# A change to a kernel

A Trainium2 kernel in Tile for eight cores. Each change is traced through the code before it is run; then its result is given, and at the end why.

## The inputs

From the reference program:

~~~python
kernel_name = 'mk_adj_preln_d2_adj_512_3db684'
~~~

The reference program's inputs, by name, type and shape, before any split over the cores:

~~~text
x: bfloat16 [4096, 512]
adj: bfloat16 [4096, 4096]
L0_gnn_W: bfloat16 [8, 512, 64]
L0_gnn_a_origin: bfloat16 [8, 64]
L0_gnn_a_dst: bfloat16 [8, 64]
L1_gnn_Wks: bfloat16 [8, 512, 64]
L1_gnn_Wqs: bfloat16 [8, 512, 64]
L1_gnn_Wvs: bfloat16 [8, 512, 64]
L1_gnn_Wo: bfloat16 [8, 64, 512]
~~~

## The kernel

This version passes the check below.

~~~python
from contextlib import ExitStack
import concourse.bass as bass
from concourse import mybir
from concourse.masks import make_identity
from concourse.replica_groups import CoreAddress, get_dma_mask_from_physical, logical_to_physical_core_id
BF = mybir.dt.bfloat16
F32 = mybir.dt.float32
U32 = mybir.dt.uint32
I32 = mybir.dt.int32
ALU = mybir.AluOpType
ACT = mybir.ActivationFunctionType
AX = mybir.AxisListType
ENG = mybir.EngineType
GROUPS = [list(range(8))]
ROUND = 12582912.0
LIMIT = 1e25
NT = 4
START = ((0, 4, 6), (0, 4, 6), (0, 0, 6), (0, 0, 5))
NS = (9, 8, 8, 8)
OFF = (0, NS[0], NS[0] + NS[1], NS[0] + NS[1] + NS[2])
NSUM = sum(NS)
PARTS = ((0, 16), (16, 24), (24, 32))
AW = 130
KVW = 512 + 8 * 65
def input_shard_spec():
    return {}
def kernel(tc, ins, outs):
    nc = tc.nc
    x, adj, out = ins["x"], ins["adj"], outs[0]
    W0, a_dst = ins["L0_gnn_W"], ins["L0_gnn_a_dst"]
    Wk, Wq, Wv, Wo = (ins["L1_gnn_" + n] for n in ("Wks", "Wqs", "Wvs", "Wo"))
    pid = nc.sync.partition_id()
    adjTd = [nc.dram_tensor(f"adjTd{t}", [4097, AW], BF) for t in range(NT)]
    kvd = nc.dram_tensor("kvd", [4097, KVW], BF)
    outd = nc.dram_tensor("outd", [NT - 1, 8, 128, 512], BF)
    outl = [nc.dram_tensor(f"outl{v}", [8, 128, 258 - 2 * v], BF) for v in range(2)]
    nc.scalar.preload_act_table_set("natural_log_exp_and_others")
    flag_pool = tc.sbuf_pool(name="flag", bufs=1)
    fp = flag_pool.__enter__()
    okall = fp.tile([1, 8, 2], BF, name="okall")
    nc.gpsimd.memset(okall[:], 1.0)
    bad = fp.tile([1, 1], I32, name="bad")
    with tc.sbuf_pool(name="keep", bufs=1) as kp, tc.sbuf_pool(name="work", bufs=2) as wp, \
            tc.psum_pool(name="ps", bufs=2) as pp, tc.manual_schedule(engines={ENG.SP, ENG.Pool}), ExitStack() as ctx:
        xt = kp.tile([128, NT, 512], BF, name="xt")
        nc.sync.dma_start(out=xt[:], in_=x[:].rearrange("(k t c) f -> c k t f", t=NT, c=8)[bass.ds(pid, 1)])
        ab = kp.tile([128, 8, 64], BF, name="ab")
        nc.scalar.dma_start(out=ab[:], in_=a_dst[:].rearrange('h d -> (h d)').unsqueeze(0).to_broadcast([128, 512]))
        w0 = kp.tile([128, 8, 4, 64], BF, name="w0")
        nc.sync.dma_start(out=w0[:], in_=W0[:].rearrange("h (p k) d -> p h k d", k=4))
        zrow = kp.tile([1, KVW], BF, name="zrow")
        nc.vector.memset(zrow[:], 0.0)
        nc.sync.dma_start(out=kvd[0:1, :], in_=zrow[:])
        for t in range(NT):
            nc.scalar.dma_start(out=adjTd[t][0:1, :], in_=zrow[:, 0:AW])
        ident = kp.tile([128, AW], BF, name="ident")
        nc.vector.memset(ident[:, 128:AW], 1.0)
        make_identity(nc, ident[:, 0:128])
        idn = ident[:, 0:128]
        eps = kp.tile([128, 1], F32, name="eps")
        nc.vector.memset(eps[:], 1e-5)
        early = tc.sbuf_pool(name="early", bufs=1)
        ep = early.__enter__()
        adjn = ep.tile([128, NT, 4096], BF, name="adjn")
        av = adj[:].rearrange("(k t c) j -> c k t j", t=NT, c=8)
        for t in range(NT):
            nc.sync.dma_start(out=adjn[:, t, :], in_=av[bass.ds(pid, 1), :, t, :])
        diag = kp.tile([128, NT], BF, name="diag")
        a = adj[:]
        nc.sync.dma_start(out=diag[:], in_=bass.AP(a.tensor, a.offset + pid * 4097, [[32 * 4097, 128], [8 * 4097, NT], [1, 1]]))
        rden = kp.tile([128, 2, NT, 8], F32, name="rden")
        okv = kp.tile([128, 3 + NT], F32, name="okv")
        G = kp.tile([128, NT, 2, 260], BF, name="G")
        Gall = [kp.tile([128, 8, 2, 260], BF, name=f"Gall{t}") for t in range(NT)]
        KV = kp.tile([128, NT, KVW], BF, name="KV")
        adjT = kp.tile([128, NT, 32, AW], BF, name="adjT")
        x1 = kp.tile([128, NT, 512], F32, name="x1")
        QT = kp.tile([128, 4, 512], BF, name="QT")
        masks = kp.tile([128, NSUM, AW], BF, name="masks")
        idx_m = kp.tile([128, NSUM], I32, name="idx_m")
        idx_kv = kp.tile([128, NSUM], I32, name="idx_kv")
        tri = ep.tile([128, 128], BF, name="tri")
        nc.gpsimd.memset(tri[:], 1.0)
        nc.gpsimd.affine_select(out=tri[:], in_=tri[:], pattern=[[1, 128]], compare_op=ALU.is_gt, fill=0.0, base=0, channel_multiplier=-1)
        slots = ep.tile([128, max(NS)], BF, name="slots")
        nc.gpsimd.iota(slots[:], pattern=[[1, max(NS)]], base=0, channel_multiplier=0, allow_small_or_imprecise_dtypes=True)
        iok = ep.tile([128, 1], F32, name="iok")
        nc.gpsimd.iota(iok[:], pattern=[[0, 1]], base=0, channel_multiplier=1, allow_small_or_imprecise_dtypes=True)
        ikt = ep.tile([128, 32], BF, name="ikt")
        nc.gpsimd.iota(ikt[:], pattern=[[1, 32]], base=1, channel_multiplier=0, allow_small_or_imprecise_dtypes=True)
        onesm = kp.tile([128, 128], BF, name="onesm")
        nc.gpsimd.memset(onesm[:], 1.0)
        ioa = ep.tile([128, 128, 32], BF, name="ioa")
        nc.gpsimd.iota(ioa[:], pattern=[[1, 128], [0, 32]], base=0, channel_multiplier=0, allow_small_or_imprecise_dtypes=True)
        onesf = ep.tile([128, 32], F32, name="onesf")
        nc.gpsimd.memset(onesf[:], 1.0)
        nc.gpsimd.memset(KV[:, :, 512:].rearrange("p t (h e) -> p t h e", e=65)[:, :, :, 64:65], 1.0)
        cc_cm = tc.collective(
            replica_groups=GROUPS,
            shared_outs=[g[:] for g in Gall] + [kvd[:], outd[:], outl[0][:], outl[1][:]],
            sems=3 * NT + 1,
        )
        cc = cc_cm.__enter__()
        def ln_stats(srcs, order=None):
            n = len(srcs)
            mv = wp.tile([128, n, 2], F32, name="mv")
            for i, s in enumerate(srcs):
                st = wp.tile([128, 6], F32, name="st")
                nc.vector.bn_stats(out=st[:], in_=s)
                nc.vector.bn_aggr(out=mv[:, i, :], in_=st[:])
            rs = wp.tile([128, n, 2], F32, name="rs")
            o = nc.scalar.activation(rs[:, :, 0], mv[:, :, 1], ACT.Ln, bias=eps[:])
            if order is not None:
                behind(o, order)
            last_op["rs"] = nc.scalar.activation(rs[:, :, 0], rs[:, :, 0], ACT.Exp, scale=-0.5)
            nc.vector.scalar_tensor_tensor(out=rs[:, :, 1], in0=mv[:, :, 0], scalar=-1.0, in1=rs[:, :, 0], op0=ALU.mult, op1=ALU.mult)
            return rs
        last_op = {}
        def behind(later, *earlier):
            for e in earlier:
                tc.add_manual_dep(later.ins, e.ins.name, mybir.DependencyInfo(mybir.DependencyClass.NoSync, mybir.DependencyReason.DATA), reason="order")
        def scaled(src, rs):
            hn = wp.tile([128, 512], BF, name="hn")
            last_op["hn"] = nc.vector.tensor_scalar(out=hn[:], in0=src, scalar1=rs[:, 0:1], scalar2=rs[:, 1:2], op0=ALU.mult, op1=ALU.add)
            return hn
        def norm_T(hn, hT):
            pt = pp.tile([128, 4, 128], BF, name="pt", tag="tr")
            hv = hn[:].rearrange("q (i k) -> q k i", k=4)
            for k in range(4):
                nc.tensor.transpose(pt[:, k, :], hv[:, k, :], idn)
            nc.scalar.activation(hT, pt[:], ACT.Relu)
        def warm(n, lhsT, rhs):
            pw = pp.tile([128, 512], F32, name="pw", tag="tr")
            for _ in range(n):
                nc.tensor.matmul(pw[:], lhsT, rhs, start=True, stop=True)
        warm(10, xt[:, 0, 0:128], xt[:, 0, :])
        rs0 = ln_stats([xt[:, t, :] for t in range(NT)])
        wtmp = wp.tile([128, 8, 4, 64], BF, name="wtmp", bufs=1)
        nc.vector.tensor_tensor(out=wtmp[:], in0=w0[:], in1=ab[:].unsqueeze(2).to_broadcast([128, 8, 4, 64]), op=ALU.mult)
        wa = kp.tile([128, 4, 8], BF, name="wa")
        waf = wp.tile([128, 8, 4], F32, name="waf", bufs=1)
        nc.vector.tensor_reduce(out=waf[:], in_=wtmp[:], op=ALU.add, axis=AX.X)
        nc.vector.tensor_copy(wa[:], waf[:].rearrange("p h k -> p k h"))
        for t in range(NT):
            hT0 = wp.tile([128, 4, 128], BF, name="hT0")
            norm_T(scaled(xt[:, t, :], rs0[:, t, :]), hT0[:])
            pt8 = pp.tile([128, 1, 8], F32, name="pt8", tag="tr")
            for k in range(4):
                nc.tensor.matmul(pt8[:, 0, 0:8], hT0[:, k, :], wa[:, k, :], start=(k == 0), stop=(k == 3))
            pm = pp.tile([128, 8, 64], F32, name="pm", tag="tr")
            for k in range(4):
                nc.tensor.matmul(pm[:], hT0[:, k, :], w0[:, :, k, :], start=(k == 0), stop=(k == 3))
            gv = G[:, t, :, :].rearrange("p b (h e) -> p (b h) e", e=65)
            nc.scalar.activation(gv[:, :, 64], pt8[:, 0, 0:8], ACT.Exp)
            nc.vector.tensor_tensor(out=gv[:, :, 0:64], in0=pm[:], in1=gv[:, :, 64:65].to_broadcast([128, 8, 64]), op=ALU.mult)
            n = cc.remote_dma_broadcast_einops(Gall[t][:].rearrange("p R b f -> p R (b f)"), G[:, t, :, :].rearrange("p b f -> p (b f)"), remote_sem=cc.sems[t], repeat="R p f -> S p R f")
            cc.wait_inc(cc.sems[t], n, acquire=[Gall[t][:]])
        wk = kp.tile([128, 8, 4, 64], BF, name="wk")
        wqp = kp.tile([128, 4, 8, 64], BF, name="wqp")
        wv = kp.tile([128, 8, 4, 64], BF, name="wv")
        wo = kp.tile([128, 4, 512], BF, name="wo")
        weights = (
            (wk, Wk[:].rearrange("h (p k) d -> p h k d", k=4)), (wv, Wv[:].rearrange("h (p k) d -> p h k d", k=4)),
            (wqp, Wq[:].rearrange("h (p k) d -> p k h d", k=4)), (wo, Wo[:].rearrange("(p two) d o -> (two d) p o", two=2)))
        a4 = adjn[:].rearrange("q t (k kt) -> q t kt k", kt=32)
        EVAC = ("sv", "sv", "ssv", "s")
        lists = [dict() for _ in range(NT)]
        def transpose_adj(t, g0=0, g1=6):
            for g in range(g0, g1):
                k0 = 6 * g
                nk = min(6, 32 - k0)
                spare = t < 3 and g % 3 == 2
                pt = pp.tile([128, 2, 512], F32, name="pta", tag="acc2" if spare else "s", bufs=1 if spare else 2)
                for u in range(nk):
                    nc.tensor.matmul(pt[:, u // 3, (u % 3) * AW:(u % 3 + 1) * AW], a4[:, t, k0 + u, :], ident[:], start=True, stop=True)
                if nk == 6:
                    src = pt[:, :, 0:3 * AW]
                    dst = adjT[:, t, k0:k0 + 6, :].rearrange("p (b u) q -> p b (u q)", b=2)
                else:
                    src = pt[:, 0, 0:nk * AW]
                    dst = adjT[:, t, k0:k0 + nk, :].rearrange("p u q -> p (u q)")
                e = EVAC[t][g % len(EVAC[t])]
                if e == "s":
                    nc.scalar.copy(dst, src)
                else:
                    (nc.vector if e == "v" else nc.gpsimd).tensor_copy(dst, src)
        def store_adj(t):
            nc.sync.dma_start(out=adjTd[t][1:, :].rearrange("(k kt) q -> k kt q", kt=32), in_=adjT[:, t, :, :])
        def load_weight(n):
            nc.sync.dma_start(out=weights[n][0][:], in_=weights[n][1])
        def list_counts(t):
            L = lists[t]
            fl = L["fl"] = ep.tile([128, 32], F32, name="fl", bufs=2)
            nc.vector.tensor_scalar(out=fl[:], in0=adjT[:, t, :, 128], scalar1=1.0, scalar2=None, op0=ALU.min)
            inc = L["inc"] = ep.tile([128, 32], F32, name="inc", bufs=2)
            tot = ep.tile([128, 3], BF, name="tot", bufs=2)
            for u, (a, b) in enumerate(PARTS):
                nc.vector.tensor_tensor_scan(out=inc[:, a:b], data0=onesf[:, a:b], data1=fl[:, a:b], initial=0.0, op0=ALU.mult, op1=ALU.add)
                nc.vector.tensor_copy(tot[:, u:u + 1], inc[:, b - 1:b])
            pb = pp.tile([128, 6], F32, name="pb", tag="tr")
            nc.tensor.matmul(pb[:, 0:3], tri[:], tot[:], start=True, stop=True)
            nc.tensor.matmul(pb[:, 3:6], onesm[:], tot[:], start=True, stop=True)
            base = L["base"] = ep.tile([128, 6], F32, name="base", bufs=2)
            nc.vector.tensor_copy(base[:], pb[:])
            for u in range(2):
                nc.vector.tensor_scalar(out=base[:, 3 + u:4 + u], in0=base[:, 3 + u:4 + u], scalar1=128.0 * START[t][u + 1], scalar2=None, op0=ALU.max)
                nc.vector.tensor_tensor(out=base[:, u + 1:u + 2], in0=base[:, u + 1:u + 2], in1=base[:, 3 + u:4 + u], op=ALU.add)
                nc.vector.tensor_tensor(out=base[:, 4 + u:5 + u], in0=base[:, 4 + u:5 + u], in1=base[:, 3 + u:4 + u], op=ALU.add)
            nc.vector.tensor_scalar(out=okv[:, 3 + t:4 + t], in0=base[:, 5:6], scalar1=128.0 * NS[t], scalar2=None, op0=ALU.is_le)
        def list_slots(t, order=None):
            L = lists[t]
            fl, inc, base = L["fl"], L["inc"], L["base"]
            pos = ep.tile([128, 32], F32, name="pos", bufs=2)
            for u, (a, b) in enumerate(PARTS):
                o = nc.vector.scalar_tensor_tensor(out=pos[:, a:b], in0=inc[:, a:b], scalar=base[:, u:u + 1], in1=fl[:, a:b], op0=ALU.add, op1=ALU.mult)
                if order is not None:
                    behind(o, order)
            nc.vector.tensor_scalar(out=pos[:], in0=pos[:], scalar1=-1.0, scalar2=None, op0=ALU.add)
            hi = ep.tile([128, 32], F32, name="hi", bufs=2)
            nc.vector.tensor_scalar(out=hi[:], in0=pos[:], scalar1=-63.75, scalar2=1.0 / 128, op0=ALU.add, op1=ALU.mult)
            nc.vector.tensor_scalar(out=hi[:], in0=hi[:], scalar1=ROUND, scalar2=-ROUND, op0=ALU.add, op1=ALU.add)
            lo = ep.tile([128, 32], BF, name="lo", bufs=2)
            nc.vector.scalar_tensor_tensor(out=lo[:], in0=hi[:], scalar=-128.0, in1=pos[:], op0=ALU.mult, op1=ALU.add)
            hib = ep.tile([128, 32], BF, name="hib", bufs=2)
            nc.vector.tensor_copy(hib[:], hi[:])
            ns = NS[t]
            oneh = ep.tile([128, 32, max(NS)], BF, name="oneh", bufs=2)
            nc.vector.tensor_tensor(out=oneh[:, :, 0:ns], in0=hib[:].unsqueeze(2).to_broadcast([128, 32, ns]),
                                    in1=slots[:, 0:ns].unsqueeze(1).to_broadcast([128, 32, ns]), op=ALU.is_equal)
            rhs = L["rhs"] = ep.tile([128, 32, 2, max(NS)], BF, name="rhs", bufs=2)
            nc.vector.tensor_scalar(out=rhs[:, :, 0, 0:ns], in0=oneh[:, :, 0:ns], scalar1=iok[:], scalar2=None, op0=ALU.mult)
            nc.vector.tensor_tensor(out=rhs[:, :, 1, 0:ns], in0=oneh[:, :, 0:ns], in1=ikt[:].unsqueeze(2).to_broadcast([128, 32, ns]), op=ALU.mult)
            oh = L["oh"] = ep.tile([128, 128, 32], BF, name="oh", bufs=2)
            nc.vector.tensor_tensor(out=oh[:], in0=lo[:].unsqueeze(1).to_broadcast([128, 128, 32]), in1=ioa[:], op=ALU.is_equal)
        def list_keys(t):
            ns, oh, rhs = NS[t], lists[t]["oh"], lists[t]["rhs"]
            pl = pp.tile([128, 2, max(NS)], F32, name="pl", tag="tr")
            for kt in range(32):
                nc.tensor.matmul(pl[:, :, 0:ns], oh[:, :, kt], rhs[:, kt, :, 0:ns], start=(kt == 0), stop=(kt == 31))
            li = ep.tile([128, max(NS)], F32, name="li", bufs=2)
            nc.vector.tensor_copy(li[:, 0:ns], pl[:, 1, 0:ns])
            c = slice(OFF[t], OFF[t] + ns)
            nc.vector.scalar_tensor_tensor(out=idx_m[:, c], in0=pl[:, 0, 0:ns], scalar=32.0, in1=li[:, 0:ns], op0=ALU.mult, op1=ALU.add)
            nc.vector.scalar_tensor_tensor(out=li[:, 0:ns], in0=li[:, 0:ns], scalar=128.0, in1=pl[:, 0, 0:ns], op0=ALU.mult, op1=ALU.add)
            nc.vector.tensor_scalar(out=idx_kv[:, c], in0=li[:, 0:ns], scalar1=-127.0, scalar2=0.0, op0=ALU.add, op1=ALU.max)
        def gather_masks(t, c0=0, c1=None):
            for c in range(c0, NS[t] if c1 is None else c1):
                i = OFF[t] + c
                nc.gpsimd.indirect_dma_start(
                    out=masks[:, i, :], out_offset=None, in_=adjTd[t][:],
                    in_offset=bass.IndirectOffsetOnAxis(ap=idx_m[:, i:i + 1].bitcast(U32), axis=0))
        accs, hTs = {}, {}
        def aggregate(t, k0, k1):
            if k0 == 0:
                accs[t] = pp.tile([128, 2, 512], F32, name="acc", tag="s" if t % 2 else "acc2", bufs=2 if t % 2 else 1)
            for kt in range(k0, k1):
                l = adjT[:, t, kt, 0:128]
                g = Gall[kt // 8]
                for u in range(2):
                    nc.tensor.matmul(accs[t][:, u, 0:260], l, g[:, kt % 8, u, :], start=(kt == 0), stop=(kt == 31))
        def residual(t, order=None):
            acc = accs.pop(t)
            rd = rden[:, 0, t, :]
            av = acc[:, :, 0:260].rearrange("p b (h e) -> p b h e", e=65)
            nc.vector.reciprocal(rd.rearrange("p (b h) -> p b h", b=2), av[:, :, :, 64])
            x1t = x1[:, t, :]
            nc.vector.tensor_tensor(out=x1t.rearrange("p (b h d) -> p b h d", b=2, h=4), in0=av[:, :, :, 0:64],
                                    in1=rd.rearrange("p (b h) -> p b h", b=2).unsqueeze(3).to_broadcast([128, 2, 4, 64]), op=ALU.mult)
            nc.vector.tensor_tensor(out=x1t, in0=x1t, in1=xt[:, t, :], op=ALU.add)
            return scaled(x1t, ln_stats([x1t], order)[:, 0, :])
        def normed(t, hn):
            hTs[t] = wp.tile([128, 4, 128], BF, name="hT", bufs=3)
            norm_T(hn, hTs[t][:])
        def project_kv(t):
            hT = hTs[t]
            pkv = pp.tile([128, 2, 512], F32, name="pkv", tag="s")
            for u, w in enumerate((wk, wv)):
                for k in range(4):
                    nc.tensor.matmul(pkv[:, u, :], hT[:, k, :], w[:, :, k, :], start=(k == 0), stop=(k == 3))
            nc.scalar.copy(KV[:, t, 0:512], pkv[:, 0, :])
            nc.vector.tensor_copy(KV[:, t, 512:].rearrange("p (h e) -> p h e", e=65)[:, :, 0:64], pkv[:, 1, :].rearrange("p (h d) -> p h d", h=8))
            dst = kvd[1 + 1024 * t:1025 + 1024 * t, :].rearrange("(R p) f -> R p f", R=8)
            n = cc.remote_dma_broadcast_einops(dst, KV[:, t, :], remote_sem=cc.sems[NT + t], repeat="R p f -> S R p f")
            cc.wait_inc(cc.sems[NT + t], n, acquire=[dst])
        def project_q(t):
            hT = hTs.pop(t)
            pq = pp.tile([128, 4, 128], F32, name="pq", tag="tr")
            for p in range(4):
                for k in range(4):
                    nc.tensor.matmul(pq[:, p, :], wqp[:, k, 2 * p:2 * p + 2, :].rearrange("p h d -> p (h d)"), hT[:, k, :], start=(k == 0), stop=(k == 3))
            nc.scalar.copy(QT[:, :, t * 128:(t + 1) * 128], pq[:])
        order = tc.manual_schedule(engines={ENG.PE})
        order.__enter__()
        transpose_adj(0)
        transpose_adj(1)
        store_adj(1)
        store_adj(0)
        list_counts(0)
        list_slots(0)
        transpose_adj(2)
        store_adj(2)
        for n in range(4):
            load_weight(n)
        list_counts(1)
        transpose_adj(3, 0, 2)
        list_slots(1)
        for g in range(2, 6):
            aggregate(0, 2 * g - 4, 2 * g - 2)
            transpose_adj(3, g, g + 1)
        store_adj(3)
        list_keys(0)
        gather_masks(0)
        list_counts(2)
        aggregate(0, 8, 20)
        list_slots(2)
        list_keys(1)
        gather_masks(1)
        list_counts(3)
        aggregate(0, 20, 32)
        hn = residual(0)
        list_slots(3, last_op["hn"])
        aggregate(1, 0, 6)
        list_keys(2)
        aggregate(1, 6, 15)
        normed(0, hn)
        aggregate(1, 15, 19)
        project_kv(0)
        project_q(0)
        gather_masks(2)
        aggregate(1, 19, 24)
        list_keys(3)
        aggregate(1, 24, 32)
        early.__exit__(None, None, None)
        hn = residual(1)
        aggregate(2, 0, 15)
        normed(1, hn)
        aggregate(2, 15, 19)
        project_kv(1)
        aggregate(2, 19, 32)
        outv = out[:].rearrange("(k t r) f -> t r k f", t=NT, r=8)
        def send(cc, t, pieces):
            for arm in tc.SwitchCoreId([ENG.Pool, ENG.SP], n=128):
                lead = arm.logical - arm.logical % 8
                phys = [logical_to_physical_core_id(lead + r, arm.node_id_4) for r in range(8)]
                root = CoreAddress.from_physical(phys[0])
                engines = [get_dma_mask_from_physical(p, phys[0]) for p in phys]
                me = arm.logical % 8
                for Y, dst, sem, _ in pieces:
                    cc.remote_dma(dst[me], Y[:], remote_sem=sem, pid=root.pnc, routing_id=root.rid, dma_engine_mask=engines[me])
                if me == 0:
                    for _, dst, sem, o in pieces:
                        cc.wait_inc(sem, sum(m.bit_count() for m in engines), acquire=[dst])
                        nc.sync.dma_start(out=o, in_=dst[:, :, 0:o.shape[-1]])
                        if dst.shape[-1] == 258:
                            nc.sync.dma_start(out=okall[:], in_=dst[:, 0:1, 256:258].rearrange("r p f -> p r f"))
        seq = [(t, c) for t, c0, c1 in ((0, 0, 4), (1, 0, 6), (2, 0, 8), (1, 6, 8), (0, 4, 9), (3, 0, 8)) for c in range(c0, c1)]
        N = len(seq)
        AHEAD = 11
        ap_ = ctx.enter_context(tc.sbuf_pool(name="att", bufs=3))
        gp = ctx.enter_context(tc.sbuf_pool(name="gat", bufs=AHEAD + 5))
        ends = {max(i for i in range(N) if seq[i][0] == t): t for t in range(NT)}
        kvs, kTs, Pms, avs, os_, Ys = {}, {}, {}, {}, {}, {}
        part = [wp.tile([128, 2, 260], F32, name=f"part{t}", bufs=1) for t in range(2)]
        def slot(i):
            return OFF[seq[i][0]] + seq[i][1]
        def gather(i):
            kvs[i] = gp.tile([128, KVW], BF, name="kv")
            nc.gpsimd.indirect_dma_start(
                out=kvs[i][:], out_offset=None, in_=kvd[0:1 + 128 * PARTS[max(u for u in range(3) if seq[i][1] >= START[seq[i][0]][u])][1], :],
                in_offset=bass.IndirectOffsetOnAxis(ap=idx_kv[:, slot(i):slot(i) + 1].bitcast(U32), axis=0))
        def keys(i):
            pt = pp.tile([128, 4, 128], BF, name="ptk", tag="tr")
            for p in range(4):
                nc.tensor.transpose(pt[:, p, :], kvs[i][:, p * 128:(p + 1) * 128], idn)
            kTs[i] = ap_.tile([128, 4, 128], BF, name="kT")
            o = (nc.scalar.copy if i < 5 else nc.vector.tensor_copy)(kTs[i][:], pt[:])
            last_op["kT"] = o
            if i == 2:
                behind(o, last_op["rs"])
        def scores(i):
            t = seq[i][0]
            kT = kTs.pop(i)
            s = pp.tile([128, 2, 4, 128], F32, name="s", tag="s")
            for p in range(4):
                for u in range(2):
                    nc.tensor.matmul(s[:, u, p, :], kT[64 * u:64 * u + 64, p, :], QT[64 * u:64 * u + 64, p, t * 128:(t + 1) * 128], start=True, stop=True)
            if i == N - 1:
                P = ap_.tile([128, 2, 4, 128], BF, name="P")
                Pms[i] = ap_.tile([128, 2, 4, 128], BF, name="Pm", bufs=5)
                for c in range(0, 4, 2):
                    nc.scalar.activation(P[:, :, c:c + 2, :], s[:, :, c:c + 2, :], ACT.Exp, scale=0.125)
                    nc.vector.tensor_tensor(out=Pms[i][:, :, c:c + 2, :], in0=P[:, :, c:c + 2, :],
                                            in1=masks[:, slot(i), 0:128].unsqueeze(1).unsqueeze(1).to_broadcast([128, 2, 2, 128]), op=ALU.mult)
                return
            P = ap_.tile([128, 8, 128], BF, name="P")
            nc.scalar.activation(P[:], s[:].rearrange("k u p q -> k (u p) q"), ACT.Exp, scale=0.125)
            Pms[i] = ap_.tile([128, 2, 4, 128], BF, name="Pm", bufs=5)
            nc.vector.tensor_tensor(out=Pms[i][:].rearrange("k u p q -> k (u p) q"), in0=P[:],
                                    in1=masks[:, slot(i), 0:128].unsqueeze(1).to_broadcast([128, 8, 128]), op=ALU.mult)
        def first(i):
            return i == 0 or (seq[i - 1][0] != seq[i][0])
        def last(i):
            return i == N - 1 or (seq[i + 1][0] != seq[i][0])
        def values(i):
            t = seq[i][0]
            if first(i):
                avs[t] = pp.tile([128, 2, 512], F32, name="av", tag="acc2", bufs=1)
            accv = avs[t][:, :, 0:260].rearrange("p b (h e) -> p b h e", e=65)
            Pm, kv = Pms.pop(i), kvs.pop(i)
            for h in range(8):
                nc.tensor.matmul(accv[:, h // 4, h % 4, :], Pm[:, h % 2, h // 2, :], kv[:, 512 + 65 * h:577 + 65 * h],
                                 start=(first(i) and h % 4 == 0), stop=last(i), skip_group_check=True)
            if last(i) and i not in ends:
                nc.scalar.copy(part[t][:], avs.pop(t)[:, :, 0:260])
        def norm(t):
            acc = avs.pop(t)
            sums = ap_.tile([128, 2, 260], F32, name="sums", bufs=2)
            if t < 2:
                nc.vector.tensor_tensor(out=sums[:], in0=acc[:, :, 0:260], in1=part[t][:], op=ALU.add)
            else:
                nc.scalar.copy(sums[:], acc[:, :, 0:260])
            sv = sums[:].rearrange("p b (h e) -> p (b h) e", e=65)
            rd = rden[:, 1, t, :]
            nc.vector.reciprocal(rd, sv[:, :, 64])
            os_[t] = ap_.tile([128, 8, 64], BF, name="o", bufs=2)
            nc.vector.tensor_tensor(out=os_[t][:], in0=sv[:, :, 0:64], in1=rd.unsqueeze(2).to_broadcast([128, 8, 64]), op=ALU.mult)
        def within(out1, v, shape):
            ge = wp.tile(shape, F32, name="ge")
            nc.vector.tensor_scalar(out=ge[:], in0=v, scalar1=1.0 / LIMIT, scalar2=None, op0=ALU.is_ge)
            nc.vector.scalar_tensor_tensor(out=ge[:], in0=v, scalar=LIMIT, in1=ge[:], op0=ALU.is_le, op1=ALU.mult)
            nc.vector.tensor_reduce(out=out1, in_=ge[:], op=ALU.min, axis=AX.XY if len(shape) == 3 else AX.X)
        def check_early():
            ge = wp.tile([128, NT, 8], F32, name="geg")
            nc.vector.tensor_scalar(out=ge[:], in0=G[:].rearrange("p t b (h e) -> p t (b h) e", e=65)[:, :, :, 64], scalar1=LIMIT, scalar2=None, op0=ALU.is_le)
            nc.vector.tensor_reduce(out=okv[:, 0:1], in_=ge[:], op=ALU.min, axis=AX.XY)
            within(okv[:, 1:2], rden[:].rearrange("p l t h -> p (l t h)")[:, 0:64 - 8], [128, 64 - 8])
            dg = wp.tile([128, NT], F32, name="dg")
            nc.vector.tensor_scalar(out=dg[:], in0=diag[:], scalar1=1.0, scalar2=None, op0=ALU.is_equal)
            nc.vector.tensor_reduce(out=okv[:, 2:3], in_=dg[:], op=ALU.min, axis=AX.X)
            nc.vector.tensor_reduce(out=okv[:, 0:1], in_=okv[:], op=ALU.min, axis=AX.X)
        def busy(n):
            if "py" not in state:
                state["py"] = [pp.tile([128, 2, 512], F32, name=f"pyl{v}", tag="s") for v in range(2)]
            for _ in range(n):
                nc.tensor.matmul(state["py"][0][:, 1, :], QT[:, 0, 0:128], QT[:, 0, :], start=True, stop=True)
        def finish(t):
            acc = avs.pop(t)
            py = state["py"]
            oT = ap_.tile([128, 4, 128], BF, name="oT", bufs=2)
            nc.vector.reciprocal(rden[:, 1, t, :].rearrange("p (b h) -> p b h", b=2), acc[:, :, 0:260].rearrange("p b (h e) -> p b h e", e=65)[:, :, :, 64])
            for u in range(2):
                sv = acc[:, u, 0:260].rearrange("p (h e) -> p h e", e=65)
                rd = rden[:, 1, t, 4 * u:4 * u + 4]
                o = ap_.tile([128, 4, 64], BF, name="ol", bufs=2)
                nc.vector.tensor_tensor(out=o[:], in0=sv[:, :, 0:64], in1=rd.unsqueeze(2).to_broadcast([128, 4, 64]), op=ALU.mult)
                pt = pp.tile([128, 2, 128], BF, name="ptl", tag="tr")
                of = o[:].rearrange("q h d -> q (h d)")
                for p in range(2):
                    nc.tensor.transpose(pt[:, p, :], of[:, p * 128:(p + 1) * 128], idn)
                nc.scalar.copy(oT[:, 2 * u:2 * u + 2, :], pt[:])
            within(okv[:, 1:2], rden[:, 1, t, :], [128, 8])
            fl = ap_.tile([128, 1], BF, name="flag", bufs=1)
            nc.vector.tensor_tensor(out=fl[:], in0=okv[:, 0:1], in1=okv[:, 1:2], op=ALU.mult)
            pf = pp.tile([1, 2], F32, name="pf", tag="tr")
            nc.tensor.matmul(pf[:], fl[:], onesm[:, 0:2], start=True, stop=True)
            for v in range(2):
                for p in range(4):
                    nc.tensor.matmul(py[v][:, 0, 0:256], oT[:, p, :], wo[:, p, 256 * v:256 * v + 256], start=(p == 0), stop=(p == 3))
                Y = ap_.tile([128, 258 - 2 * v], BF, name=f"Yl{v}", bufs=1)
                if v == 0:
                    nc.vector.tensor_copy(Y[:, 256:258], onesm[:, 0:2])
                    nc.vector.tensor_scalar(out=Y[0:1, 256:258], in0=pf[0:1, :], scalar1=127.5, scalar2=None, op0=ALU.is_ge)
                nc.vector.tensor_tensor(out=Y[:, 0:256], in0=py[v][:, 0, 0:256], in1=x1[:, t, 256 * v:256 * v + 256], op=ALU.add)
                Ys[t, v] = Y
        def norm_T1(t):
            pt = pp.tile([128, 4, 128], BF, name="pto", tag="tr")
            of = os_[t][:].rearrange("q h d -> q (h d)")
            for p in range(4):
                nc.tensor.transpose(pt[:, p, :], of[:, p * 128:(p + 1) * 128], idn)
            os_[t] = ap_.tile([128, 4, 128], BF, name="oT", bufs=2)
            nc.scalar.copy(os_[t][:], pt[:])
        def project(t):
            oT = os_.pop(t)
            py = pp.tile([128, 512], F32, name="py", tag="tr")
            for p in range(4):
                nc.tensor.matmul(py[:], oT[:, p, :], wo[:, p, :], start=(p == 0), stop=(p == 3))
            Ys[t] = ap_.tile([128, 512], BF, name="Y", bufs=2)
            nc.vector.tensor_tensor(out=Ys[t][:], in0=py[:], in1=x1[:, t, :], op=ALU.add)
        todo, after, state = [], {}, dict(hold=False, g=0, k=0)
        def gathers(n):
            while state["g"] < min(n, N):
                gather(state["g"])
                state["g"] += 1
        def transposed(n):
            while state["k"] < min(n, N):
                keys(state["k"])
                state["k"] += 1
        def step(i):
            transposed(i + 2)
            if i < N:
                scores(i)
                todo.append(i)
            if state["hold"]:
                state["hold"] = False
            else:
                while len(todo) > 2 or (todo and i >= N):
                    j = todo.pop(0)
                    values(j)
                    if j >= N - 3:
                        busy(3 if j < N - 2 else 2)
                    if j in ends:
                        if j == N - 1:
                            finish(ends[j])
                            nc.sync.addr_align(256, offset=0, max_nops=0)
                            send(cc, ends[j], [(Ys.pop((ends[j], v)), outl[v][:], cc.sems[3 * NT - 1 + v], outv[ends[j]][:, :, 256 * v:256 * v + 256]) for v in range(2)])
                            break
                        norm(ends[j])
                        after[i + 2] = (norm_T1, ends[j])
                        after[i + 3] = (project, ends[j])
                    if last(j):
                        state["hold"] = i < N
                        break
            if i in after:
                stage, t = after.pop(i)
                stage(t)
            for t in list(Ys):
                if state["g"] >= N:
                    send(cc, t, [(Ys.pop(t), outd[t], cc.sems[2 * NT + t], outv[t])])
        hn = residual(2)
        aggregate(3, 0, 15)
        normed(2, hn)
        aggregate(3, 15, 19)
        gathers(8)
        project_kv(2)
        gather_masks(3, 0, 4)
        aggregate(3, 19, 32)
        project_q(1)
        transposed(1)
        hn = residual(3, last_op["kT"])
        transposed(2)
        project_q(2)
        step(0)
        gathers(14)
        normed(3, hn)
        step(1)
        step(2)
        project_kv(3)
        gather_masks(3, 4)
        project_q(3)
        i = 3
        while i < N or todo or after or Ys:
            gathers(i + AHEAD + 1)
            step(i)
            if i == N - 2:
                check_early()
            i += 1
        order.__exit__(None, None, None)
        cc_cm.__exit__(None, None, None)
        okp = fp.tile([1, 1], F32, name="okp")
        nc.vector.tensor_reduce(out=okp[:], in_=okall[:], op=ALU.min, axis=AX.XY)
        nc.vector.tensor_scalar(out=bad[:], in0=okp[:], scalar1=0.5, scalar2=None, op0=ALU.is_lt)
    again = nc.values_load(bad[0:1, 0:1], min_val=0, max_val=1)
    with tc.If(again > 0):
        dense(tc, ins, out)
    flag_pool.__exit__(None, None, None)
def dense(tc, ins, out):
    nc = tc.nc
    x, adj = ins["x"], ins["adj"]
    mxd = nc.dram_tensor("mxd", [4096, 512], BF)
    sd = nc.dram_tensor("sd", [4096, 8], F32)
    td = nc.dram_tensor("td", [8, 4096], F32)
    x1d = nc.dram_tensor("x1d", [4096, 512], F32)
    kd = nc.dram_tensor("kd", [512, 4096], BF)
    qd = nc.dram_tensor("qd", [512, 4096], BF)
    vd = nc.dram_tensor("vd", [4096, 512], BF)
    with tc.sbuf_pool(name="dense", bufs=1) as dp, tc.psum_pool(name="dps", bufs=2) as pp:
        ident = dp.tile([128, 128], BF, name="dident")
        make_identity(nc, ident[:])
        identf = dp.tile([128, 128], F32, name="didentf")
        make_identity(nc, identf[:])
        eps = dp.tile([128, 1], F32, name="deps")
        nc.vector.memset(eps[:], 1e-5)
        def weight(name):
            w = dp.tile([128, 4, 8, 64], BF, name="w" + name)
            for k in range(4):
                nc.sync.dma_start(out=w[:, k, :, :], in_=ins[name][:, 128 * k:128 * k + 128, :].rearrange("h p d -> p h d"))
            return w
        def spread(name):
            a = dp.tile([128, 8, 64], BF, name="a" + name)
            nc.sync.dma_start(out=a[:], in_=ins[name][:].rearrange("h d -> (h d)").unsqueeze(0).to_broadcast([128, 512]))
            return a
        def transpose4(dst, src):
            pt = pp.tile([128, 4, 128], BF, name="dpt")
            for k in range(4):
                nc.tensor.transpose(pt[:, k, :], src[:, 128 * k:128 * k + 128], ident[:])
            nc.scalar.copy(dst, pt[:])
        def normed_T(src):
            st = dp.tile([128, 6], F32, name="dst")
            nc.vector.bn_stats(out=st[:], in_=src)
            mv = dp.tile([128, 2], F32, name="dmv")
            nc.vector.bn_aggr(out=mv[:], in_=st[:])
            rs = dp.tile([128, 2], F32, name="drs")
            nc.scalar.activation(rs[:, 0:1], mv[:, 1:2], ACT.Ln, bias=eps[:])
            nc.scalar.activation(rs[:, 0:1], rs[:, 0:1], ACT.Exp, scale=-0.5)
            nc.vector.scalar_tensor_tensor(out=rs[:, 1:2], in0=mv[:, 0:1], scalar=-1.0, in1=rs[:, 0:1], op0=ALU.mult, op1=ALU.mult)
            hn = dp.tile([128, 512], BF, name="dhn")
            nc.scalar.activation(hn[:], src, ACT.Relu, scale=rs[:, 0:1], bias=rs[:, 1:2])
            hT = dp.tile([128, 4, 128], BF, name="dhT")
            transpose4(hT[:], hn[:])
            return hT
        def times(hT, w):
            pm = pp.tile([128, 512], F32, name="dpm")
            for k in range(4):
                nc.tensor.matmul(pm[:], hT[:, k, :], w[:, k, :, :], start=(k == 0), stop=(k == 3))
            return pm
        def softmax_rows(logits, d, h):
            rows = dp.tile([128, 32, 64], BF, name="drows")
            nc.sync.dma_start(out=rows[:], in_=d[:, bass.ds(h * 64, 64)].rearrange("(kt p) f -> p kt f", p=128))
            rowsf = rows[:].rearrange("p kt f -> p (kt f)")
            m = dp.tile([128, 1], F32, name="dm")
            nc.vector.tensor_reduce(out=m[:], in_=logits, op=ALU.max, axis=AX.X)
            nc.vector.tensor_scalar(out=m[:], in0=m[:], scalar1=-1.0, scalar2=None, op0=ALU.mult)
            P = dp.tile([128, 4096], BF, name="dP")
            nc.scalar.activation(P[:], logits, ACT.Exp, bias=m[:])
            den = dp.tile([128, 1], F32, name="dden")
            nc.vector.tensor_reduce(out=den[:], in_=P[:], op=ALU.add, axis=AX.X)
            nc.vector.reciprocal(den[:], den[:])
            acc = dp.tile([128, 64], F32, name="dsum")
            nc.vector.memset(acc[:], 0.0)
            with tc.For_i(0, 8, 1) as g:
                PT = dp.tile([128, 4, 128], BF, name="dPT")
                transpose4(PT[:], P[:, bass.ds(g * 512, 512)])
                pa = pp.tile([128, 64], F32, name="dacc")
                for k in range(4):
                    nc.tensor.matmul(pa[:], PT[:, k, :], rowsf[:, bass.ds(g * 256 + 64 * k, 64)], start=(k == 0), stop=(k == 3))
                nc.vector.tensor_tensor(out=acc[:], in0=acc[:], in1=pa[:], op=ALU.add)
            return acc, den
        w0, wk, wq, wv = (weight(n) for n in ("L0_gnn_W", "L1_gnn_Wks", "L1_gnn_Wqs", "L1_gnn_Wvs"))
        ao, ad = spread("L0_gnn_a_origin"), spread("L0_gnn_a_dst")
        wo = dp.tile([128, 4, 512], BF, name="dwo")
        nc.sync.dma_start(out=wo[:], in_=ins["L1_gnn_Wo"][:].rearrange("(p two) d o -> (two d) p o", two=2))
        big = dp.tile([128, 4096], F32, name="dbig")
        logits = dp.tile([128, 4096], F32, name="dlogits")
        an = dp.tile([128, 4096], BF, name="dan")
        xt = dp.tile([128, 512], BF, name="dxt")
        x1 = dp.tile([128, 512], F32, name="dx1")
        with tc.For_i(0, 4096, 128) as i:
            nc.sync.dma_start(out=xt[:], in_=x[bass.ds(i, 128), :])
            hT = normed_T(xt[:])
            pm = times(hT, w0)
            mb = dp.tile([128, 8, 64], BF, name="dmb")
            nc.scalar.copy(mb[:], pm[:].rearrange("p (h d) -> p h d", h=8))
            nc.sync.dma_start(out=mxd[bass.ds(i, 128), :], in_=mb[:].rearrange("p h d -> p (h d)"))
            for a, first in ((ao, True), (ad, False)):
                pr = dp.tile([128, 8, 64], F32, name="dpr")
                nc.vector.tensor_tensor(out=pr[:], in0=pm[:].rearrange("p (h d) -> p h d", h=8), in1=a[:], op=ALU.mult)
                sc = dp.tile([128, 8], F32, name="dsc")
                nc.vector.tensor_reduce(out=sc[:], in_=pr[:], op=ALU.add, axis=AX.X)
                if first:
                    nc.sync.dma_start(out=sd[bass.ds(i, 128), :], in_=sc[:])
                else:
                    pt = pp.tile([8, 128], F32, name="dacc")
                    nc.tensor.transpose(pt[:], sc[:], identf[:])
                    tt = dp.tile([8, 128], F32, name="dtt")
                    nc.vector.tensor_copy(tt[:], pt[:])
                    nc.sync.dma_start(out=td[:, bass.ds(i, 128)], in_=tt[:])
        with tc.For_i(0, 4096, 128) as i:
            nc.sync.dma_start(out=xt[:], in_=x[bass.ds(i, 128), :])
            nc.scalar.dma_start(out=an[:], in_=adj[bass.ds(i, 128), :])
            sc = dp.tile([128, 8], F32, name="dsc")
            nc.scalar.dma_start(out=sc[:], in_=sd[bass.ds(i, 128), :])
            nc.vector.tensor_scalar(out=an[:], in0=an[:], scalar1=0.0, scalar2=None, op0=ALU.is_gt)
            nc.vector.tensor_scalar(out=big[:], in0=an[:], scalar1=-1.0, scalar2=1e30, op0=ALU.add, op1=ALU.mult)
            with tc.For_i(0, 8, 1) as h:
                nc.sync.dma_start(out=logits[:], in_=td[bass.ds(h, 1), :].to_broadcast([128, 4096]))
                nc.vector.scalar_tensor_tensor(out=logits[:], in0=logits[:], scalar=sc[:, bass.ds(h, 1)], in1=big[:], op0=ALU.add, op1=ALU.add)
                acc, rden = softmax_rows(logits[:], mxd, h)
                nc.vector.scalar_tensor_tensor(out=x1[:, bass.ds(h * 64, 64)], in0=acc[:], scalar=rden[:], in1=xt[:, bass.ds(h * 64, 64)], op0=ALU.mult, op1=ALU.add)
            nc.sync.dma_start(out=x1d[bass.ds(i, 128), :], in_=x1[:])
            hT = normed_T(x1[:])
            vb = dp.tile([128, 512], BF, name="dvb")
            nc.scalar.copy(vb[:], times(hT, wv)[:])
            nc.sync.dma_start(out=vd[bass.ds(i, 128), :], in_=vb[:])
            for w, d in ((wk, kd), (wq, qd)):
                rb = dp.tile([128, 512], BF, name="drb")
                nc.scalar.copy(rb[:], times(hT, w)[:])
                rT = dp.tile([128, 4, 128], BF, name="drT")
                transpose4(rT[:], rb[:])
                nc.sync.dma_start(out=d[:, bass.ds(i, 128)].rearrange("(c p) j -> p c j", p=128), in_=rT[:])
        with tc.For_i(0, 4096, 128) as i:
            nc.scalar.dma_start(out=x1[:], in_=x1d[bass.ds(i, 128), :])
            nc.scalar.dma_start(out=an[:], in_=adj[bass.ds(i, 128), :])
            nc.vector.tensor_tensor(out=an[:, bass.ds(i, 128)], in0=an[:, bass.ds(i, 128)], in1=ident[:], op=ALU.max)
            nc.vector.tensor_scalar(out=big[:], in0=an[:], scalar1=-1.0, scalar2=1e16, op0=ALU.add, op1=ALU.mult)
            o = dp.tile([128, 512], BF, name="dvb")
            with tc.For_i(0, 8, 1) as h:
                QT = dp.tile([64, 128], BF, name="dQT")
                nc.scalar.dma_start(out=QT[:], in_=qd[bass.ds(h * 64, 64), bass.ds(i, 128)])
                KT = dp.tile([64, 4096], BF, name="dKT")
                nc.scalar.dma_start(out=KT[:], in_=kd[bass.ds(h * 64, 64), :])
                for c in range(8):
                    ps = pp.tile([128, 512], F32, name="dpm")
                    nc.tensor.matmul(ps[:], QT[:], KT[:, 512 * c:512 * c + 512], start=True, stop=True)
                    nc.vector.scalar_tensor_tensor(out=logits[:, 512 * c:512 * c + 512], in0=ps[:], scalar=0.125, in1=big[:, 512 * c:512 * c + 512], op0=ALU.mult, op1=ALU.add)
                acc, rden = softmax_rows(logits[:], vd, h)
                nc.vector.tensor_scalar(out=o[:, bass.ds(h * 64, 64)], in0=acc[:], scalar1=rden[:], scalar2=None, op0=ALU.mult)
            oT = dp.tile([128, 4, 128], BF, name="dhT")
            transpose4(oT[:], o[:])
            py = pp.tile([128, 512], F32, name="dpm")
            for p in range(4):
                nc.tensor.matmul(py[:], oT[:, p, :], wo[:, p, :], start=(p == 0), stop=(p == 3))
            nc.vector.tensor_tensor(out=xt[:], in0=py[:], in1=x1[:], op=ALU.add)
            nc.sync.dma_start(out=out[bass.ds(i, 128), :], in_=xt[:])
~~~

## The check

Each version is built for the chip and then run in the instruction-level simulator with its race detector on. The run must end, and the outputs must be finite and agree with the reference within bounds. A version can fail by a data race, a semaphore race, a deadlock, NaN or inf, wrong values, a read of memory that it has not written, or a refusal by the build. The simulator fills memory that was never written with NaN and refuses most reads of bytes that still belong to an earlier tile. Tile gives a tile its slot at its first write; tiles of one tag take their slots in the order in which the code first writes them, while other ready work may be reordered; a deadlock over slots is found when the kernel is built. The race detector takes semaphore waits and drains, with what follows from them, as order. Queue order serves between TensorE's matmuls and transposes, except in the row-tile case below; on another engine it does not order a compute instruction's write after an earlier compute instruction's read, whatever the distance. It also counts as data races, when nothing orders them, two engines on one PSUM bank and 32-partition quadrant, reads included; two matmuls from different row tiles of one tiling mode into one bank and quadrant; and two Pool instructions in which different Q7 cores both read or both write the same 16 partitions, the cores being counted from each operand's start partition. A wait on an engine's compute instruction covers its earlier compute instructions. Most reads of SBUF or PSUM bytes last written under another tensor's name are refused, padding included.

## Change 1, to the kernel above

~~~diff
--- before.py
+++ after.py
@@ -415,15 +415,21 @@
         def norm(t):
             acc = avs.pop(t)
             sums = ap_.tile([128, 2, 260], F32, name="sums", bufs=2)
-            if t < 2:
+            e = nc.vector if t == 0 else nc.gpsimd
+            if t == 0:
                 nc.vector.tensor_tensor(out=sums[:], in0=acc[:, :, 0:260], in1=part[t][:], op=ALU.add)
             else:
                 nc.scalar.copy(sums[:], acc[:, :, 0:260])
+                if t == 1:
+                    e.tensor_tensor(out=sums[:], in0=sums[:], in1=part[t][:], op=ALU.add)
             sv = sums[:].rearrange("p b (h e) -> p (b h) e", e=65)
             rd = rden[:, 1, t, :]
-            nc.vector.reciprocal(rd, sv[:, :, 64])
+            if t == 0:
+                e.reciprocal(rd, sv[:, :, 64])
+            else:
+                e.tensor_tensor(out=rd, in0=onesm[:, 0:8], in1=sv[:, :, 64], op=ALU.divide)
             os_[t] = ap_.tile([128, 8, 64], BF, name="o", bufs=2)
-            nc.vector.tensor_tensor(out=os_[t][:], in0=sv[:, :, 0:64], in1=rd.unsqueeze(2).to_broadcast([128, 8, 64]), op=ALU.mult)
+            e.tensor_tensor(out=os_[t][:], in0=sv[:, :, 0:64], in1=rd.unsqueeze(2).to_broadcast([128, 8, 64]), op=ALU.mult)
         def within(out1, v, shape):
             ge = wp.tile(shape, F32, name="ge")
             nc.vector.tensor_scalar(out=ge[:], in0=v, scalar1=1.0 / LIMIT, scalar2=None, op0=ALU.is_ge)
@@ -515,14 +521,15 @@
                             send(cc, ends[j], [(Ys.pop((ends[j], v)), outl[v][:], cc.sems[3 * NT - 1 + v], outv[ends[j]][:, :, 256 * v:256 * v + 256]) for v in range(2)])
                             break
                         norm(ends[j])
-                        after[i + 2] = (norm_T1, ends[j])
-                        after[i + 3] = (project, ends[j])
+                        d = (2, 6, 4, 0)[ends[j]]
+                        after.setdefault(i + d, []).append((norm_T1, ends[j]))
+                        after.setdefault(i + d + 1, []).append((project, ends[j]))
                     if last(j):
                         state["hold"] = i < N
                         break
             if i in after:
-                stage, t = after.pop(i)
-                stage(t)
+                for stage, t in after.pop(i):
+                    stage(t)
             for t in list(Ys):
                 if state["g"] >= N:
                     send(cc, t, [(Ys.pop(t), outd[t], cc.sems[2 * NT + t], outv[t])])
~~~

### Trace

1. Hunks, in order.
- Hunk 1, `norm(t)`: picks `e = nc.vector if t == 0 else nc.gpsimd`. For t=1 the PSUM `acc` is now copied by ScalarE into `sums`, and Pool adds `part[1]` in place. For t=1 and 2 the reciprocal becomes a Pool divide of `onesm[:, 0:8]` by `sv[:, :, 64]`, and the multiply into tag "o" moves to Pool. It touches `sums`, `part`, `rden`, `onesm`, "o" and PSUM tag "acc2".
- Hunk 2, `step`: `norm_T1` and `project` come `d = (2, 6, 4, 0)[ends[j]]` and d+1 steps later. `after` now holds lists. It touches the order of tags "tr", "oT", "Y" and the sends.

2. The loop by hand. `seq` has 4+6+8+2+5+8 = 33 entries: t0 at 0–3, t1 at 4–9, t2 at 10–17, t1 at 18–19, t0 at 20–24, t3 at 25–32. So `ends` = {17:2, 19:1, 24:0, 32:3}. At step 5 `todo` is 3,4,5, value 3 is popped, `last` holds, and step 6 skips. Step 7 pops 4 and 5. Step 11 pops 9 and stores `part[1]`; step 12 skips; step 13 catches up.

3. Late trips. Step 19 pops 17: `norm(2)`, with `norm_T1(2)` at 23 and `project(2)` at 24. Step 20 skips. Step 21 pops 18 and 19: `norm(1)`, with `norm_T1(1)` at 27 and `project(1)` at 28. Step 22 skips, 23 pops 20 and 21, 24 pops 22, 25 pops 23, and 26 pops 24: `norm(0)`, with `norm_T1(0)` at 28 and `project(0)` at 29. Key 28 therefore collides. `after.setdefault(i + d, []).append` keeps both, and `for stage, t in after.pop(i):` runs project(1) and then norm_T1(0). Nothing is lost.

4. Can a stage be keyed to a step already past, or left after the loop? The smallest d is 2 for tiles that reach it, and t=3 breaks out after `finish` before `d` is read. The last key is 29, below 33. At step 33 `todo` is 31,32 and `finish` runs with `after` empty, so the loop ends.

5. Does `norm` on Pool touch PSUM? GpSimd has no PSUM port. The lines give `sums`, `part` (from `wp`), `rden`, `onesm` and "o", all SBUF. `acc` is read only by `nc.scalar.copy` for t=1 and 2, and by VectorE for t=0. That operand rule is met.

6. Bank conflicts: `avs` has one buffer of "acc2". After norm(1) the next `av` tile is first written by values(20), which must wait for the ScalarE copy as the tile's last reader. No second engine reads that tile in norm(1), since the add moved to SBUF. ScalarE replaces VectorE as the sole reader.

7. Who writes `part[1]`? values(9) does `nc.scalar.copy(part[t][:], avs.pop(t)[:, :, 0:260])` because 9 is last and not in `ends`. `part[0]` comes from values(3). Both precede norm in the code, and the tile dependency carries ScalarE to Pool. Shapes are [128,2,260] F32 on all three operands.

8. Shapes of the divide: `sv` is [128,8,65], so `sv[:, :, 64]` is [128,8] with a step of 65; `rd` is [128,8]; `onesm[:, 0:8]` is [128,8] BF holding 1.0 from the memset at the start. The order is in0/in1 = 1/denominator. Column 64 is the sum of the ones column in KV, as before. Is a bf16/F32 divide legal on Pool? The GpSimd page describes elementwise work as a software kernel computing in fp32 and gives no restriction on this op. The Trainium skill does not say that divide is among its operations, so some build risk stays open.

9. Pool after Pool: add, divide, multiply depend on one another. The Trainium skill's GPSIMD page warns that consecutive Pool instructions do not order different Q7 cores. All operands here start at partition 0 and cover 128 partitions, so core k reads what core k wrote, and Tile's tracked dependencies add semaphores for reads after writes. The two-different-cores case does not arise.

10. Pool is in manual order, so can these ops block a gather that they need? At i=19 `gathers(31)` has issued 0–30 before norm(2). norm(2) needs values(17), hence kv 17, mask 17 and scores 17, all issued earlier. Gather 31 then follows at i=20 and gather 32 at i=21, before norm(1), which needs only up to 19. With 16 kv buffers, gather 31 wants kv 15 free and gather 32 wants kv 16, both consumed before norm(2). `gather_masks` calls all come before the loop. No cycle.

11. Pool compute against sends: send(2) comes at step 24 since `state["g"]` is 33 from step 21, send(1) at 28, send(0) at 29. Their order, 2, 1, 0, is the same on every core. No Pool compute follows send(2), as norm(0) stays on VectorE. Semaphores `2 * NT + t` are each used once. The root's waits on SP concern sends that depend on nothing later.

12. Slots. "o": t2 in A, t1 in B, t0 wants A at step 26; its reader norm_T1(2) was issued at step 23. "sums": the third wants t2's, last read by Pool's multiply at step 19. "oT": 2, 1, 0, then finish's. The third, at 28, wants t2's, read by project at 24; finish's wants t1's, read by project(1) at 28. "Y": t0 at 29 wants t2's, sent at 24. Each release stands earlier in the code than the write that waits on it.

13. "tr" with two buffers at step 28: ptk(29), py(1), pto(0). py(1) takes the slot of pto(1), freed by the copy that makes its own oT; pto(0) takes that of ptk(29), freed by the kT copy. TensorE's order therefore waits only backwards. At step 27 ptk(28) and pto(1) likewise have earlier readers.

14. Does `check_early` at i=31 read `rden` unwritten? It reads flat 0–55: layer 0 for all t, and layer 1 for t=0..2, written by steps 19, 21 and 26. Pool's writes are ordered to VectorE's read by the same tile. The fourth slice is written and checked in `finish`.

15. Values: the divide equals the reciprocal up to rounding, and the in-place add equals the former fused one. No pool grows.

16. Weighing: no ordering, slot or value fault was found. The riskiest new access is Pool reading `sums`, just copied by ScalarE; the line `nc.scalar.copy(sums[:], acc[:, :, 0:260])` on the same tile closes it through the tracked dependency. The remaining doubt is builder acceptance of divide on Pool. The forecast is a pass.

Verdict before the run: it passes the check (chance of passing: 85 in 100).

### Result

The version was refused by the build.

~~~text
AssertionError: tensor_tensor on nc.gpsimd: divide with in0 dt.bfloat16, in1 dt.float32 and out dt.float32 has no Pool-engine datapath: with a floating-point out the Pool engine runs only pow, or add, subtract and mult on floating-point inputs (neuron-cc: NCC_IBIR766 "the Pool engine only supports pow/add/subtract/mult for float TensorTensor", or NCC_IXCG966 / NCC_IXCG083 when in0 is a 32- or 64-bit integer); use nc.vector.tensor_tensor
~~~

## Trying a fix

The build refuses a Pool `tensor_tensor` with `divide`, in0 bfloat16, in1 float32 and out float32. Only one line fits: `e.tensor_tensor(out=rd, in0=onesm[:, 0:8], in1=sv[:, :, 64], op=ALU.divide)`, where `onesm` is BF and `sums` and `rden` are F32. Change 1 added it for t=1 and t=2; by the step order norm(2), at step 19, meets it first. The message allows Pool only pow, or add, subtract and mult on floating inputs, so casting `onesm` would not help. The repair can supply 1/denominator in `rd` from another engine. `nc.vector.reciprocal` did that before the change and still does for t=0. The add of `part[1]` and the multiply into tag "o" are allowed operations with F32 inputs and stay on Pool; no other divide is printed.

~~~diff
--- before.py
+++ after.py
@@ -425,8 +425,5 @@
             sv = sums[:].rearrange("p b (h e) -> p (b h) e", e=65)
             rd = rden[:, 1, t, :]
-            if t == 0:
-                e.reciprocal(rd, sv[:, :, 64])
-            else:
-                e.tensor_tensor(out=rd, in0=onesm[:, 0:8], in1=sv[:, :, 64], op=ALU.divide)
+            nc.vector.reciprocal(rd, sv[:, :, 64])
             os_[t] = ap_.tile([128, 8, 64], BF, name="o", bufs=2)
             e.tensor_tensor(out=os_[t][:], in0=sv[:, :, 0:64], in1=rd.unsqueeze(2).to_broadcast([128, 8, 64]), op=ALU.mult)
~~~

The only divide is gone, and Pool keeps one add and two multiplies of allowed kinds. For t=1 the order becomes ScalarE copy, Pool add, VectorE reciprocal, Pool multiply; tracked dependencies on `sums` and `rden` join them. The multiply now holds Pool until VectorE is done, but that reciprocal needs nothing later on Pool. No tile or buffer is added. The delayed stages have not yet run, so a hidden slot or ordering fault remains the main risk. Chance of passing: 88 in 100.

The patched version passed the check.

The run confirms that the refusal is gone and that the delayed stages pass with it; the patched version was not run on a chip. The patch cures the fault for the check. It gives up the reciprocal on Pool for t=1 and t=2, so the Pool work there now waits for VectorE. The Pool add and multiplies and the later `norm_T1` and `project` stay. No other printed line needs the same mending.

## Why change 1 failed

The rule that decides the case comes from the build's message: on Pool an elementwise operation on two tensors is settled by its kind together with its input and output types, and a floating-point output leaves only a short list. The message names only the engine, the operation and the types, so the refusal does not turn on order or slots.

Before the change, `norm` ran its reciprocal and its multiply on VectorE for every tile that reached it, and its add on VectorE for t=0 and t=1, so no line there met the Pool rule.

On a chip. The build refuses this version, so no program exists and nothing reaches a chip.

The trace in hindsight. Step 8 reached the right line and asked "Is a bf16/F32 divide legal on Pool?", then rested on a page that "gives no restriction on this op". Step 16 kept this as the remaining doubt and still forecast a pass. The operand rule had to be settled before any ordering mattered.

The printed code gave a hint: the old line used VectorE's `reciprocal`, and the change swapped it for a divide of ones only where `e` is Pool. The unchanged kernel has no `ALU.divide` and no `tensor_tensor` on Pool, so nothing there supported the new form. That hint shows an untested operation; the exact allowed set had to be known.

Step 15's comparison of the divide with the reciprocal concerns an instruction that the build refuses, so that part settles nothing. The schedule in steps 2 and 3 agrees with the code, and the patched version, which keeps that schedule, passed.

To carry over. When a change moves elementwise work to Pool, check each operation with its operand and output types: by this message a `tensor_tensor` with a floating-point output allows only pow, or add, subtract and mult on floating-point inputs, so a divide must not be left as an open doubt.
